# A change to a kernel

A Trainium2 kernel in raw Bass. Each change is traced through the code before it is run; then its result is given, and at the end why.

## The inputs

From the reference program:

~~~python
kernel_name = 'mk_metaformer_d2_conv_nchw256_r4_5c0ffc'
~~~

The reference program's inputs, by name, type and shape:

~~~text
x: float32 [4, 64, 56, 56]
L0_conv_conv1_w: float32 [16, 64]
L0_conv_bn_gamma: float32 [16]
L0_conv_bn_beta: float32 [16]
L0_conv_bn_mean: float32 [16]
L0_conv_bn_var: float32 [16]
L0_conv_conv2_w: float32 [196, 16]
L0_conv_conv2_b: float32 [196]
L0_ffn_gate_w: float32 [64, 16]
L0_ffn_gate_b: float32 [16]
L0_ffn_w1: float32 [16, 64, 128]
L0_ffn_w2: float32 [16, 64, 128]
L0_ffn_w3: float32 [16, 128, 64]
L1_conv_S1s: float32 [48, 64, 3, 3]
L1_conv_S2s: float32 [6, 72, 64]
L1_conv_U1s: float32 [6, 8, 64]
L1_conv_U2s: float32 [432, 64, 3, 3]
L1_conv_bias: float32 [64]
L1_ffn_U_i: float32 [64, 64]
L1_ffn_V_i: float32 [64, 64]
L1_ffn_b_i: float32 [64]
L1_ffn_U_f: float32 [64, 64]
L1_ffn_V_f: float32 [64, 64]
L1_ffn_b_f: float32 [64]
L1_ffn_U_c: float32 [64, 64]
L1_ffn_V_c: float32 [64, 64]
L1_ffn_b_c: float32 [64]
L1_ffn_U_o: float32 [64, 64]
L1_ffn_V_o: float32 [64, 64]
L1_ffn_b_o: float32 [64]
~~~

## The kernel

This version passes the check below. Parts that the changes do not touch are left out, as marked.

~~~python
import concourse.bass as bass
from concourse import mybir
from contextlib import ExitStack
F32 = mybir.dt.float32
F16 = mybir.dt.float16
I32 = mybir.dt.int32
U32 = mybir.dt.uint32
ACT = mybir.ActivationFunctionType
ALU = mybir.AluOpType
AX = mybir.AxisListType
B, C, H, W = 4, 64, 56, 56
Q = B // 2
TOK = Q * W
K7, PAD7 = 7, 3
G, GC, CR = 4, 16, 16
E, HID = 16, 128
TERMS, RANK = 6, 8
LR = TERMS * RANK
LK = RANK * 9
HALF = W // 2
LN_C_EPS, LN_T_EPS, BN_EPS = 1e-6, 1e-5, 1e-5
RSQRT_MAGIC = 1597463007
NEWTON = 3
CMHALF, C15, CONE, CZERO, CHALF = range(5)
LEAD = 4
LAG = 5
XN_ROWS = PAD7 + H + LEAD
N3_TOP = 4
N3_ROWS = N3_TOP + H + 3
X_ROWS = H + LAG
TAPS = [(i, j0, n) for i in range(K7) for j0, n in ((0, 4), (4, 3))]
NT = len(TAPS)
EG = 2
NG = E // EG
MEAN_AT = (0, 1)
CONV1_AT = 0
VAR_AT = (3, 4)
RSB_AT = (8, 9)
TAP_AT = [2, 5, 6, 7, 10, 14] + list(range(15, 23))
LOGIT_AT, DUP_AT = 11, 12
GATE_AT = ("12b", "13a", "14a", "14a", "15b", "16b", "17b", "18b", "19b")
DT_AT = 20
EX0, EXP = 23, 3
CONV_AT = [EX0 + 1 + EXP * k for k in range(9)]
OUT3_AT, RES3_AT, OUT2_AT = 49, 50, 51
PRODUCTS = 4 + 2 * 3
PRE1_AT = {6: (0,), 7: (1,), 13: (2, 3), 14: (4,), 15: (5,), 16: (6,), 17: (7,), 18: (8,), 19: (9,)}
PRE0_AT = {50: (0, 1), 51: (2, 3), 52: (4, 5), 53: (6, 7), 54: (8, 9)}
def build_program(nc, x, conv1_w, bn_gamma, bn_beta, bn_mean, bn_var, conv2_w, conv2_b, gate_w, gate_b,
                  w1, w2, w3, S1s, S2s, U1s, U2s, conv_bias, U_i, V_i, b_i, U_c, V_c, b_c, U_o, V_o, b_o, out):
    with ExitStack() as ctx:
        def sb(name, shape, dt=F32):
            return ctx.enter_context(nc.sbuf_tensor(name, shape, dt))
        def pb(name):
            return ctx.enter_context(nc.psum_tensor(name, [128, 512], F32))
        def sem(name):
            return ctx.enter_context(nc.semaphore(name))
        X = sb("X", [128, X_ROWS, Q, W])
        XN = sb("XN", [128, XN_ROWS, Q, W + 2 * PAD7])
        N3 = sb("N3", [128, N3_ROWS, Q, W + 2])
        SL = sb("SL", [128, 4, Q, W])
        XC = sb("XC", [128, 4, Q, W])
        SQ = sb("SQ", [128, 4, Q, W])
        VE = sb("VE", [TOK, 4, 2])
        RS_Y = sb("RS_Y", [TOK, 4, 2])
        RS_T = sb("RS_T", [TOK, 4, 2])
        RS_V = sb("RS_V", [TOK, 4, 2])
        RSE = sb("RSE", [TOK, 4, 2, C])
        RSB = sb("RSB", [128, 4, Q, W])
        CST = sb("CST", [128, 5])
# ... lines 71 to 76 left out
        REP = sb("REP", [33, 128])
        W2T = sb("W2T", [33, G * K7 * K7])
        BNV = sb("BNV", [CR, 4])
        BNT = sb("BNT", [CR, 4])
        BNS = sb("BNS", [CR, 2])
        BN = sb("BN", [96, 2])
        PM3 = sb("PM3", [96, 3, 2])
        PM = sb("PM", [128, 2])
        MHI = sb("MHI", [128, 1])
        MLO = sb("MLO", [128, 1])
# ... lines 87 to 90 left out
        WT = sb("WT", [128, K7 * K7, 2, G, GC], F16)
        RED = sb("RED", [128, TOK], F16)
        REDF = sb("REDF", [128, TOK])
        PROD = sb("PROD", [128, NT, 4 * TOK])
        WM = sb("WM", [128, 2, 2, E, HID], F16)
        W3 = sb("W3", [128, E, C])
        GW = sb("GW", [128, 2, E])
        GB = sb("GB", [1, 2, E])
        SEL = sb("SEL", [64, 2, E, HID], F16)
        DP = sb("DP", [64, TOK], F16)
        DH = sb("DH", [2 * E, TOK], F16)
        XS = sb("XS", [128, 2 * TOK], F16)
        XH = sb("XH", [128, 2 * TOK], F16)
        LG = sb("LG", [TOK, 2, E])
        MX = sb("MX", [TOK, 2, 8])
        NMX = sb("NMX", [TOK, 2])
        IX = sb("IX", [TOK, 2, 8], U32)
        IXF = sb("IXF", [TOK, 2, 8])
        EX = sb("EX", [TOK, 2, E])
        DM = sb("DM", [TOK, 2, 2, E])
        D1 = sb("D1", [TOK, 2, E])
        DS = sb("DS", [TOK, 2])
        DR = sb("DR", [TOK, 2])
        DD = sb("DD", [TOK, 2, E])
        IOTI = sb("IOTI", [TOK, E], I32)
        IOT = sb("IOT", [TOK, E])
        TH = sb("TH", [128, EG * 2 * TOK])
        UU = sb("UU", [128, EG * 2 * TOK])
        VV = sb("VV", [128, EG * 2 * TOK])
        HD = sb("HD", [128, EG, 2, TOK])
# ... lines 121 to 124 left out
        WC = sb("WC", [128, 9, 128])
        CB = sb("CB", [128, 1])
        UW = sb("UW", [128, 2, 3, 2, C])
        VF = sb("VF", [128, 3, C])
        VH = sb("VH", [128, 3, C], F16)
        VW = sb("VW", [128, 3, 2, C], F16)
        BW = sb("BW", [1, 3, 2, C])
        ONE = sb("ONE", [1, 2 * TOK])
        HIST = sb("HIST", [128, W, B])
        HHI = sb("HHI", [128, W, B], F16)
        HLO = sb("HLO", [128, W, B], F16)
        SCAN = [sb(f"SCAN{k}", [128, B, 6]) for k in range(2)]
        TO = sb("TO", [128, 2, B])
        OUT = sb("OUT", [128, Q, W])
        ID = sb("ID", [128, 128])
        IDUP = sb("IDUP", [128, 2, 128])
        MEAN = sb("MEAN", [128, 128])
        MEAN2 = sb("MEAN2", [128, 2])
        GATES = [pb(f"GATES{k}") for k in range(2)]
        CT = pb("CT")
        TAPB = pb("TAPB")
        H1B = pb("H1B")
        H2B = pb("H2B")
        DB = pb("DB")
        YB = pb("YB")
        STATE = CT[:, 0:24].rearrange("z (s b k) -> z s b k", s=2, k=3)
        TC = CT[:, 32:36]
# ... lines 152 to 165 left out
        N_X = 2 * Q
# ... lines 167 to 169 left out
        XI = X[:, 0:H].rearrange("z h q w -> z q h w")
        out_v = out.rearrange("(q p) c h w -> p c h q w", p=2)
        def col(v):
            return v.rearrange("(a b) -> a b", b=1)
        def row(v):
            return v.rearrange("(a b) -> a b", a=1)
# ... lines 176 to 192 left out
        w_loads += [(BW[:, k, m, :], row(v)) for k, v in enumerate((b_c, b_i, b_o)) for m in range(2)]
        counted = [s[n] for n in names
                   if n not in "ld_x ld_w set_pool set_dve set_pe dve_link mean_set rep_set".split() and n[:4] != "lead"]
        @block.sync
        def _(sp):
            for c in counted:
                sp.sem_inc(c, 16 if c is ostored else 1)
            sp.wait_ge(set_pool, 5)
            for k, (dst, src) in enumerate(w_loads):
                sp.dma_start(dst, src).then_inc(ld_w, 16)
            with sp.Fori(0, H) as r:
                sp.wait_ge(oadd_done, 1 + 2 * r + 2)
                for p in range(2):
                    sp.dma_start(out_v[p, :, r, :, :], OUT[64 * p:64 * p + 64, :, :]).then_inc(ostored, 16)
            sp.wait_ge(ostored, 16 + 32 * H)
        def const(k, like):
            shape = list(like.shape)
            c = CST[0:shape[0], k:k + 1]
            for _ in range(len(shape) - 2):
                c = c.unsqueeze(1)
            return c.broadcast_to(shape)
        def keep(pool, dst, src):
            return pool.tensor_tensor(dst, src, const(CONE, src), ALU.mult)
        def rsqrt(pool, y, t, nv, v, done, base):
            pool.tensor_tensor(nv, v, const(CMHALF, v), ALU.mult).then_inc(done, 1)
            pool.tensor_scalar(y.bitcast(I32), v.bitcast(I32), -0.5, float(RSQRT_MAGIC), ALU.mult, ALU.add).then_inc(done, 1)
            n = 2
            for _ in range(NEWTON):
# ... lines 221 to 224 left out
                pool.wait_ge(done, base + n + 2)
                pool.tensor_tensor(t, t, const(C15, t), ALU.add).then_inc(done, 1)
                pool.wait_ge(done, base + n + 3)
                pool.tensor_tensor(y, y, t, ALU.mult).then_inc(done, 1)
# ... lines 229 to 233 left out
        RSN = 4 + 4 * NEWTON
        ACC = NT + 3
        def next_inputs(pool, j, lstm):
            pool.wait_ge(pre0_done, 1 + j)
            if lstm:
                pool.wait_ge(pre1_done, 1 + j - LAG + 1)
            pool.tensor_tensor(XN4[:, :, :], XC[:, 3], RSB[:, 3], ALU.mult).then_inc(xn4_done, 1)
# ... lines 241 to 253 left out
        def pool_row(pool, j, involution, lstm):
            if lstm:
                pool.wait_ge(res4n_done, 1 + j)
                pool.wait_ge(oadd_done, 1 + 2 * (j - LAG))
                keep(pool, RES4[:, :, :], RES4_NEXT[:, :, :]).then_inc(res4_done, 1)
            pool.wait_ge(ve_done, 1 + 2 * j + 2)
            pool.wait_ge(rsb_done, 1 + 2 * j)
            rsqrt(pool, RS_Y[:, :, :], RS_T[:, :, :], RS_V[:, :, :], VE[:, :, :], rs_step, 1 + RSN * j)
            pool.wait_ge(rsc_done, 1 + 2 * j + 2)
            pool.wait_ge(logit_done, 1 + j)
            if involution:
                pool.tensor_tensor(XN[:, j + (LEAD + PAD7), :, PAD7:PAD7 + W], XC[:, 0], RSB[:, 0], ALU.mult)
            pool.tensor_tensor(XN2[:, :].rearrange("z (q w) -> z q w", q=Q), XC[:, 1], RSB[:, 1], ALU.mult)
            pool.tensor_tensor(N3[:, j + (N3_TOP - 2), :, 1:1 + W], XC[:, 2], RSB[:, 2], ALU.mult).then_inc(xn_done, 1)
            if lstm:
                pool.wait_ge(res4_done, 1 + j - LAG + 1)
            keep(pool, RES4_NEXT[:, :, :], SL[:, 3]).then_inc(res4n_done, 1)
            if not involution:
                next_inputs(pool, j, lstm)
            if involution:
                a = ACC * j
                for g, (_, _, n) in enumerate(TAPS):
                    if g:
                        pool.wait_ge(prod_done, 1 + NT * j + g + 1)
                        pool.wait_ge(acc_step, 1 + a + g - 1)
                        pool.tensor_tensor(PROD[:, 0, 0:n * TOK], PROD[:, 0, 0:n * TOK], PROD[:, g, 0:n * TOK],
                                           ALU.add).then_inc(acc_step, 1)
                    if g == NT // 2:
                        next_inputs(pool, j, lstm)
                pool.wait_ge(acc_step, 1 + a + NT - 1)
                pool.tensor_tensor(PROD[:, 0, 0:2 * TOK], PROD[:, 0, 0:2 * TOK], PROD[:, 0, 2 * TOK:4 * TOK],
                                   ALU.add).then_inc(acc_step, 1)
                pool.wait_ge(acc_step, 1 + a + NT)
                pool.tensor_tensor(PROD[:, 0, 0:TOK], PROD[:, 0, 0:TOK], PROD[:, 0, TOK:2 * TOK],
                                   ALU.add).then_inc(acc_step, 1)
                pool.wait_ge(acc_step, 1 + a + NT + 1)
                pool.tensor_tensor(PROD[:, 0, 0:TOK], PROD[:, 0, 0:TOK],
                                   X[:, j, :, :].rearrange("z q w -> z (q w)"), ALU.add).then_inc(acc_step, 1)
            if lstm:
                out_half(pool, j, 0, (acc_step, 1 + ACC * j + NT + 2) if involution else (xn4_done, 1 + j + 1))
            pool.wait_ge(slot2_done, 1 + j + 1)
            if involution:
                pool.wait_ge(acc_step, 1 + ACC * j + NT + 2)
                keep(pool, SL[:, 1], PROD[:, 0, 0:TOK].rearrange("z (q w) -> z q w", q=Q)).then_inc(acc_step, 1)
                pool.tensor_copy(SL[:, 0], X[:, j + LAG, :, :]).then_inc(slot1_done, 1)
            else:
                keep(pool, SL[:, 1], const(CZERO, SL[:, 1])).then_inc(slot1_done, 1)
            if lstm:
                out_half(pool, j, 1, (slot1_done, 1 + j + 1))
        @block.gpsimd
        def _(pool):
            pool.memset(W1C[:, :, :, :], 0.0).then_inc(set_pool, 1)
            pool.memset(W2T[:, :], 0.0).then_inc(set_pool, 1)
            pool.memset(GW[:, :, :], 0.0).then_inc(set_pool, 1)
            for k, v in ((CMHALF, -0.5), (C15, 1.5), (CONE, 1.0), (CZERO, 0.0), (CHALF, 0.5)):
                last = pool.memset(CST[:, k:k + 1], v)
            last.then_inc(set_pool, 1)
            pool.memset(UW[:, :, :, :, :], 0.0).then_inc(set_pool, 1)
            pool.memset(ID[:, :], 0.0).then_inc(set_pool, 1)
            pool.wait_ge(set_pool, 6)
            pool.affine_select(out=ID[:, :], in_=ID[:, :], compare_op=ALU.not_equal, fill=1.0, base=0,
                               pattern=[[-1, 128]], channel_multiplier=1).then_inc(set_pool, 1)
            pool.memset(PM3[:, :, :], 1.0).then_inc(set_pool, 1)
            pool.wait_ge(set_pool, 8)
            pool.affine_select(out=PM3[:, :, :], in_=PM3[:, :, :], compare_op=ALU.is_ge, fill=0.0, base=0,
                               pattern=[[-32, 3], [-CR, 2]], channel_multiplier=1).then_inc(set_pool, 1)
            pool.wait_ge(set_pool, 9)
            pool.affine_select(out=PM3[:, :, :], in_=PM3[:, :, :], compare_op=ALU.is_ge, fill=0.0, base=CR - 1,
                               pattern=[[32, 3], [CR, 2]], channel_multiplier=-1).then_inc(set_pool, 1)
            pool.iota(IOTI[:, :], pattern=[[1, E]], base=0, channel_multiplier=0).then_inc(set_pool, 1)
            pool.memset(N3[:, :, :, :], 0.0).then_inc(set_pool, 1)
            pool.memset(SL[:, :, :, :], 0.0).then_inc(set_pool, 1)
            pool.memset(X[:, H:X_ROWS], 0.0).then_inc(set_pool, 1)
            pool.wait_ge(ld_w, 16 * len(w_loads))
            pool.tensor_scalar(BNT[:, 0:1], BNV[:, 3:4], BN_EPS, None, ALU.add).then_inc(set_pool, 1)
            pool.memset(BNT[:, 1:2], -0.5).then_inc(set_pool, 1)
            pool.wait_ge(set_pool, 16)
            pool.tensor_tensor(BNT[:, 2:3], BNT[:, 0:1], BNT[:, 1:2], ALU.pow).then_inc(set_pool, 1)
            pool.wait_ge(ld_x, 16 * N_X)
            pool.tensor_copy(SL[:, 0], X[:, LEAD, :, :]).then_inc(lead_xn, 1)
            pool.wait_ge(lead_ve, 1)
            rsqrt(pool, RS_Y[:, :, :], RS_T[:, :, :], RS_V[:, :, :], VE[:, :, :], lead_rs, 0)
            pool.wait_ge(lead_rsc, 2)
            pool.wait_ge(set_dve, 1)
            for i in range(LEAD):
                pool.tensor_tensor(XN[:, i + PAD7, :, PAD7:PAD7 + W], XC[:, i], RSB[:, i], ALU.mult).then_inc(lead_xn, 1)
            with pool.Fori(0, LAG) as j:
                pool_row(pool, j, True, False)
            with pool.Fori(LAG, H) as j:
                pool_row(pool, j, True, True)
            with pool.Fori(H, H + LAG) as j:
                pool_row(pool, j, False, True)
        def act_fill(act, j, t, involution):
            if t == MEAN_AT[1] + 1:
                act.wait_ge(xc_done, 1 + j + 1)
                act.activation(SQ[:, :, :, :], XC[:, :, :, :], ACT.Square).then_inc(sq_done, 1)
            if t == VAR_AT[1]:
                act.wait_ge(var_done, 1 + j + 1)
                act.wait_ge(rs_step, 1 + RSN * j)
                vb = H2B[0:TOK, 0:8].rearrange("z (s p) -> z s p", s=4)
                for k, eps in ((0, LN_C_EPS), (1, LN_T_EPS)):
                    act.activation(VE[:, k:4:2], vb[:, k:4:2], ACT.Copy, bias=eps).then_inc(ve_done, 1)
            for k in range(2):
                if t == RSB_AT[k]:
                    act.wait_ge(rsb_done, 1 + 2 * j + k + 1)
                    if k == 0:
                        act.wait_ge(xn4_done, 1 + j)
                    act.activation(RSB[:, 2 * k:2 * k + 2].rearrange("z s q w -> z (s q w)"),
                                   (H2B, YB)[k][:, 0:2 * TOK], ACT.Copy).then_inc(rsc_done, 1)
            if t == CONV1_AT and involution:
                act.wait_ge(conv1_done, 1 + j + 1)
                act.wait_ge(redlo_done, 1 + j)
                act.wait_ge(tap_done, 1 + NT * j)
                for dst, a in ((RED, 0), (REDF, 64)):
                    act.activation(dst[a:96, :], TAPB[a:96, 0:TOK], ACT.Relu, scale=BN[a:96, 0:1], bias=BN[a:96, 1:2])\
                        .then_inc(relu_done, 1)
            if t == DUP_AT + 1:
                act.wait_ge(dup_done, 1 + j + 1)
                act.activation(XS[0:64, :], H1B[0:64, 0:2 * TOK], ACT.Copy).then_inc(xhi_done, 1)
                act.activation(XH[64:128, :], H1B[64:128, 0:2 * TOK], ACT.Copy).then_inc(xhi_done, 1)
            if t == LOGIT_AT + 3:
                act.wait_ge(ngmax_done, 1 + j + 1)
                for p in range(2):
                    act.activation(EX[:, p, :], LG[:, p, :], ACT.Exp, bias=NMX[:, p:p + 1]).then_inc(exp_done, 1)
            if t == DT_AT:
                act.wait_ge(dT_done, 1 + j + 1)
                act.wait_ge(db_done, 1 + NG * j)
                for dst in (DP, DH):
                    act.activation(dst[0:2 * E, :], DB[0:2 * E, 0:TOK], ACT.Copy).then_inc(dp_step, 1)
            k, r = divmod(t - EX0, EXP)
            if r == 0 and 0 <= k < NG:
                act.wait_ge(h1_done, 1 + NG * j + k + 1)
                act.activation(TH[:, :], H1B[:, 0:EG * 2 * TOK], ACT.Tanh, scale=0.5).then_inc(tanh_done, 1)
        def act_row(act, j, involution, lstm):
            for t in range(W):
                if lstm:
                    n = (j - LAG) * W + t
                    c, w = divmod(t, HALF)
                    act.wait_ge(gates_done, 1 + n + 1)
                    act.activation(SCAN[t % 2][:, :, 1:4], gi[c][:, w, :, :], ACT.Tanh).then_inc(gact_done, 1)
                    act.activation(TO[:, t % 2, :], go[c][:, w, :], ACT.Tanh).then_inc(oact_done, 1)
                    act.wait_ge(cell_done, 1 + n + 1)
                    act.activation(TC, STATE[:, t % 2, :, 2], ACT.Tanh, scale=0.5).then_inc(tc_done, 1)
                act_fill(act, j, t, involution)
        @block.scalar
        def _(act):
            for p in range(2):
                for q in range(Q):
                    act.dma_start(XI[64 * p:64 * p + 64, q], x_dram[p, :, q, :].rearrange("c (h w) -> c h w", h=H))\
                        .then_inc(ld_x, 16)
            act.wait_ge(lead_xc, 1)
            act.activation(SQ[:, :, :, :], XC[:, :, :, :], ACT.Square).then_inc(lead_sq, 1)
            act.wait_ge(lead_var, 1)
            act.activation(VE[:, :, :], H2B[0:TOK, 0:8].rearrange("z (s p) -> z s p", s=4), ACT.Copy, bias=LN_C_EPS)\
                .then_inc(lead_ve, 1)
            act.wait_ge(lead_rsb, 1)
            for k in range(2):
                act.activation(RSB[:, 2 * k:2 * k + 2].rearrange("z s q w -> z (s q w)"), (H2B, YB)[k][:, 0:2 * TOK],
                               ACT.Copy).then_inc(lead_rsc, 1)
            act.wait_ge(set_dve, 3)
            with act.Fori(0, LAG) as j:
                act_row(act, j, True, False)
            with act.Fori(LAG, H) as j:
                act_row(act, j, True, True)
            with act.Fori(H, H + LAG) as j:
                act_row(act, j, False, True)
        def window(row_j, i, j0, n):
            a = XN[:, row_j + i, :, j0:j0 + W]
            return bass.AP(a.tensor, a.offset, [a.ap[0], [1, n], a.ap[1], a.ap[2]])
        GAT = len(GATE_AT)
        def gating(dve, j, k):
            if k:
                dve.wait_ge(gat_step, 1 + GAT * j + k)
            logits = DB[0:TOK, 0:2 * E].rearrange("z (p e) -> z p e", p=2)
            pair = [TOK, 2, 2, E]
            if k == 0:
                dve.wait_ge(logit_done, 1 + j + 1)
                dve.tensor_copy(LG[:, :, :], logits)
                for p in range(2):
                    last = dve.max(MX[:, p, :], logits[:, p, :])
            elif k == 1:
                dve.tensor_scalar(NMX[:, :], MX[:, :, 0], -1.0, None, ALU.mult).then_inc(ngmax_done, 1)
                for p in range(2):
                    last = dve.max_index(IX[:, p, :], MX[:, p, :], LG[:, p, :])
            elif k == 2:
                last = dve.tensor_copy(IXF[:, :, :], IX[:, :, :])
            elif k == 3:
                last = dve.tensor_tensor(DM[:, :, :, :], IOT[:, :].unsqueeze(1).unsqueeze(1).broadcast_to(pair),
                                         IXF[:, :, 0:2].rearrange("z p m -> z m p").unsqueeze(3).broadcast_to(pair),
                                         ALU.is_equal)
            elif k == 4:
                dve.wait_ge(exp_done, 1 + 2 * j + 2)
                last = dve.tensor_tensor(DM[:, :, :, :], DM[:, :, :, :], EX[:, :, :].unsqueeze(1).broadcast_to(pair),
                                         ALU.mult)
            elif k == 5:
                last = dve.tensor_tensor(D1[:, :, :], DM[:, 0], DM[:, 1], ALU.add)
            elif k == 6:
                last = dve.tensor_reduce(DS[:, :], D1[:, :, :], AX.X, ALU.add)
            elif k == 7:
                last = dve.reciprocal(DR[:, :], DS[:, :])
            elif k == 8:
                dve.wait_ge(dT_done, 1 + j)
                last = dve.tensor_tensor(DD[:, :, :], D1[:, :, :], DR[:, :].unsqueeze(2).broadcast_to([TOK, 2, E]), ALU.mult)
            last.then_inc(gat_step, 1)
        def digits_rest(dve, j):
            dve.wait_ge(xhi_done, 1 + 2 * j + 2)
            dve.tensor_tensor(XS[64:128, :], H1B[64:128, 0:2 * TOK], XH[64:128, :], ALU.subtract).then_inc(xslo_done, 1)
        def dve_fill_a(dve, j, t, involution):
            if t == MEAN_AT[1] + 1:
                dve.wait_ge(mean_done, 1 + j + 1)
                dve.wait_ge(xn4_done, 1 + j)
                dve.tensor_tensor(XC[:, :, :, :].rearrange("z s q w -> z (s q w)"),
                                  SL[:, :, :, :].rearrange("z s q w -> z (s q w)"), H1B[:, 0:4 * TOK], ALU.subtract)\
                    .then_inc(xc_done, 1)
            if involution and t - 1 in TAP_AT:
                g = TAP_AT.index(t - 1)
                i, j0, n = TAPS[g]
                dve.wait_ge(tap_done, 1 + NT * j + g + 1)
                dve.tensor_tensor(PROD[:, g, 0:n * TOK].rearrange("z (k q w) -> z k q w", k=n, q=Q),
                                  TAPB[:, 0:n * TOK].rearrange("z (k q w) -> z k q w", k=n, q=Q),
                                  window(j, i, j0, n), ALU.mult).then_inc(prod_done, 1)
            for k in range(GAT):
                if GATE_AT[k] == f"{t}a":
                    gating(dve, j, k)
                    if k == 2:
                        digits_rest(dve, j)
            k, r = divmod(t - EX0, EXP)
            if r == 2 and 0 <= k < NG:
                dve.wait_ge(tanh_done, 1 + NG * j + k + 1)
                dve.wait_ge(v_done, 1 + NG * j + k)
                dve.scalar_tensor_tensor(out=UU[:, :], in0=TH[:, :], scalar=1.0, in1=H1B[:, 0:EG * 2 * TOK],
                                         op0=ALU.add, op1=ALU.mult).then_inc(u_done, 1)
            if r == 0 and 0 <= k - 1 < NG:
                dve.wait_ge(h2_done, 1 + NG * j + k)
                dve.wait_ge(u_done, 1 + NG * j + k)
                dve.wait_ge(hd_done, 1 + NG * j + k - 1)
                dve.tensor_tensor(VV[:, :], UU[:, :], H2B[:, 0:EG * 2 * TOK], ALU.mult).then_inc(v_done, 1)
            if r == 1 and 0 <= k - 1 < NG:
                dve.wait_ge(db_done, 1 + NG * j + k)
                dve.wait_ge(v_done, 1 + NG * j + k)
                dve.wait_ge(w3_done, 1 + NG * j + k - 1)
                dve.tensor_tensor(HD[:, :, :, :].rearrange("z e p n -> z (e p n)"), VV[:, :], DB[:, 0:EG * 2 * TOK],
                                  ALU.mult).then_inc(hd_done, 1)
        def dve_fill_b(dve, j, t, involution):
            if t == CONV1_AT + 1 and involution:
                dve.wait_ge(relu_done, 1 + 2 * j + 2)
                dve.tensor_tensor(RED[64:96, :], REDF[64:96, :], RED[64:96, :], ALU.subtract).then_inc(redlo_done, 1)
            for k in range(GAT):
                if GATE_AT[k] == f"{t}b":
                    gating(dve, j, k)
            if t == DT_AT + 1:
                dve.wait_ge(dp_step, 1 + 3 * j + 2)
                dve.tensor_tensor(DP[32:64, :], DB[0:32, 0:TOK], DH[:, :], ALU.subtract).then_inc(dp_step, 1)
        def dve_end(dve, j, t):
            if t == OUT3_AT:
                dve.wait_ge(conv_done, 1 + j + 1)
                dve.wait_ge(res4n_done, 1 + j + 1)
                dve.scalar_tensor_tensor(out=SL[:, 3], in0=TAPB[:, 0:TOK].rearrange("z (q w) -> z q w", q=Q),
                                         scalar=CB[:, 0:1], in1=RES3[:, :, :], op0=ALU.add, op1=ALU.add)\
                    .then_inc(slot3_done, 1)
            if t == RES3_AT:
                dve.wait_ge(slot3_done, 1 + j + 1)
                dve.tensor_copy(RES3[:, :, :], SL[:, 2]).then_inc(res3_done, 1)
            if t == OUT2_AT:
                dve.wait_ge(w3_done, 1 + NG * (j + 1))
                dve.wait_ge(res3_done, 1 + j + 1)
                dve.tensor_tensor(SL[:, 2], SL[:, 1], YB[:, 0:TOK].rearrange("z (q w) -> z q w", q=Q), ALU.add)\
                    .then_inc(slot2_done, 1)
        def dve_row(dve, j, involution, lstm):
            for t in range(W):
                if lstm:
                    n = (j - LAG) * W + t
                    sc = SCAN[t % 2]
                dve_fill_a(dve, j, t, involution)
                if lstm:
                    dve.wait_ge(gact_done, 1 + n + 1)
                    dve.wait_ge(hc_done, 1 + n)
                    flat = sc[:, :, :].rearrange("z b k -> z (b k)")
                    dve.tensor_tensor_scan(STATE[:, t % 2, :, :].rearrange("z b k -> z (b k)"), flat[:, 0:6 * B:2],
                                           flat[:, 1:6 * B:2], 0.0, op0=ALU.mult, op1=ALU.add).then_inc(cell_done, 1)
                dve_fill_b(dve, j, t, involution)
                dve_end(dve, j, t)
                if lstm:
                    dve.wait_ge(tc_done, 1 + n + 1)
                    dve.wait_ge(oact_done, 1 + n + 1)
                    for dst, done in ((HHI, hhi_done), (HIST, h_done)):
                        dve.scalar_tensor_tensor(out=dst[:, t, :], in0=TO[:, t % 2, :], scalar=1.0, in1=TC,
                                                 op0=ALU.add, op1=ALU.mult).then_inc(done, 1)
                    dve.wait_ge(h_done, 1 + n + 1)
                    dve.tensor_tensor(HLO[:, t, :], HIST[:, t, :], HHI[:, t, :], ALU.subtract).then_inc(hlo_done, 1)
                    dve.scalar_tensor_tensor(out=SCAN[(t + 1) % 2][:, :, 5], in0=HIST[:, t, :], scalar=0.5,
                                             in1=STATE[:, t % 2, :, 2], op0=ALU.mult, op1=ALU.mult).then_inc(hc_done, 1)
                    if t == HALF - 1:
                        dve.wait_ge(ocopy_done, 1 + 4 * (j - LAG))
                    if t == W - 1:
                        dve.wait_ge(ocopy_done, 1 + 4 * (j - LAG) + 2)
        @block.vector
        def _(dve):
            dve.memset(XN[:, :, :, :], 0.0).then_inc(set_dve, 1)
            step = [0]
            def link(ins):
                step[0] += 1
                ins.then_inc(setup_step, 1)
                dve.wait_ge(setup_step, step[0])
# ... lines 558 to 567 left out
            for tile_, v in ((REP, 0.0), (PM, 1.0), (MHI, 0.0), (MLO, 0.0), (SEL, 0.0), (DP, 0.0), (RES3, 0.0),
                             (HIST, 0.0), (HHI, 0.0), (HLO, 0.0), (ONE, 1.0), (SCAN[0], 0.0), (SCAN[1], 0.0), (WC, 0.0), (IDUP, 0.0), (TH, 0.0), (RED, 1.0)):
                link(dve.memset(tile_[:], v))
            link(dve.memset(STATE, 0.0))
            for k in range(2):
                link(dve.memset(SCAN[k][:, :, 4:5], 1.0))
            dve.wait_ge(set_pool, 17)
# ... lines 575 to 623 left out
            for p in range(2):
                h = slice(64 * p, 64 * p + 64)
                link(dve.tensor_scalar(WC[h, 0:8, h], H1B[h, 0:8 * C].rearrange("z (k c) -> z k c", k=8),
                                       1.0 / (2 * TERMS), None, ALU.mult))
                dve.tensor_scalar(WC[h, 8, h], H2B[h, 0:C], 1.0 / (2 * TERMS), None, ALU.mult).then_inc(set_dve, 1)
            with dve.Fori(0, LAG) as j:
                dve_row(dve, j, True, False)
            with dve.Fori(LAG, H) as j:
                dve_row(dve, j, True, True)
            with dve.Fori(H, H + LAG) as j:
                dve_row(dve, j, False, True)
# ... lines 635 to 651 left out
        RS_BANKS = (H2B, YB)
        def variances(pe, a, b):
            for k in range(a, b):
                last = pe.matmul(H2B[0:TOK, 2 * k:2 * k + 2], SQ[:, k].rearrange("z q w -> z (q w)"), MEAN2[:, :],
                                 start=True, stop=True, skip_group_check=True)
            return last
        def spread_rs(pe, a, b):
            for k in range(a, b):
                last = pe.matmul(RS_BANKS[k // 2][:, (k % 2) * TOK:(k % 2 + 1) * TOK], RSE[:, k].rearrange("z p c -> z (p c)"),
                                 ID[0:TOK, 0:TOK], start=True, stop=True, skip_group_check=True)
            return last
        def pe_fill(pe, j, t, involution, lstm):
            if t == CONV1_AT and involution:
                pe.wait_ge(slot3_done, 1 + j)
                pe.matmul(TAPB[0:96, 0:TOK], W1C[:, :, :, :].rearrange("z r p o -> z (r p o)"),
                          XN[:, j + PAD7, :, PAD7:PAD7 + W], start=True, stop=True).then_inc(conv1_done, 1)
            for k in range(2):
                if t == MEAN_AT[k]:
                    if k == 0:
                        pe.wait_ge(slot1_done, 1 + j)
                        pe.wait_ge(slot2_done, 1 + j)
                        pe.wait_ge(slot3_done, 1 + j)
                        pe.wait_ge(u_done, 1 + NG * j)
                    n = 2 * k * TOK
                    last = pe.matmul(H1B[:, n:n + 2 * TOK], MEAN[:, :],
# ... lines 677 to 690 left out
            if t == LOGIT_AT:
                pe.wait_ge(xn_done, 1 + j + 1)
                pe.wait_ge(hd_done, 1 + NG * j)
                pe.matmul(DB[0:TOK, 0:2 * E], ONE[0:1, 0:TOK], GB[0:1, :, :].rearrange("z p e -> z (p e)"),
                          start=True, stop=False, skip_group_check=True)
                pe.matmul(DB[0:TOK, 0:2 * E], XN2[:, :], GW[:, :, :].rearrange("z p e -> z (p e)"), start=False, stop=True,
                          skip_group_check=True).then_inc(logit_done, 1)
            if lstm:
                for k in PRE1_AT.get(t, ()):
                    if k == 0:
                        pe.wait_ge(oact_done, 1 + (j - LAG) * W)
                    last = prefill(pe, 1, k)
                    if k == PRODUCTS - 1:
                        last.then_inc(pre1_done, 1)
            if t == DT_AT:
                pe.wait_ge(gat_step, 1 + GAT * (j + 1))
                pe.matmul(DB[0:2 * E, 0:TOK], DD[:, :, :].rearrange("z p e -> z (p e)"), ID[0:TOK, 0:TOK], start=True,
                          stop=True, skip_group_check=True).then_inc(dT_done, 1)
            if involution and t in TAP_AT:
                g = TAP_AT.index(t)
                if g == 0:
                    pe.wait_ge(redlo_done, 1 + j + 1)
                    pe.wait_ge(relu_done, 1 + 2 * j + 2)
                i, j0, n = TAPS[g]
                pe.wait_ge(prod_done, 1 + NT * j + g)
                for m in range(n):
                    last = pe.matmul(TAPB[:, m * TOK:(m + 1) * TOK],
                                     WT[:, i * K7 + j0 + m].rearrange("z p g c -> z (p g c)"), RED[:, :],
                                     start=(m == 0), stop=True, skip_group_check=True)
                last.then_inc(tap_done, 1)
# ... lines 721 to 723 left out
                    last = pe.matmul(H1B[:, p * TOK:(p + 1) * TOK], IDUP[:, p, :], XN2[:, :], start=True, stop=True,
                                     skip_group_check=True)
                last.then_inc(dup_done, 1)
            k, r = divmod(t - EX0, EXP)
            if r == 0 and 0 <= k < NG:
                if k == 0:
                    pe.wait_ge(xslo_done, 1 + j + 1)
                    pe.wait_ge(xhi_done, 1 + 2 * j + 2)
                pe.wait_ge(u_done, 1 + NG * j + k)
                expert_in(pe, H1B, 0, k).then_inc(h1_done, 1)
            if r == 1 and 0 <= k < NG:
                pe.wait_ge(v_done, 1 + NG * j + k)
                expert_in(pe, H2B, 1, k).then_inc(h2_done, 1)
            if r == 2 and 0 <= k < NG:
                pe.wait_ge(hd_done, 1 + NG * j + k)
                if k == 0:
                    pe.wait_ge(dp_step, 1 + 3 * j + 3)
                spread_weights(pe, k, 0)
            if r == 0 and 0 <= k - 1 < NG:
                spread_weights(pe, k - 1, 1).then_inc(db_done, 1)
            if r == 2 and 0 <= k - 1 < NG:
                pe.wait_ge(hd_done, 1 + NG * j + k)
                if k == 1:
                    pe.wait_ge(slot2_done, 1 + j)
                for m in range(EG):
                    for p in range(2):
# ... lines 750 to 765 left out
            for k in PRE0_AT.get(t, ()):
                if k == 0:
                    pe.wait_ge(xn4_done, 1 + j + 1)
                    if lstm:
                        pe.wait_ge(oact_done, 1 + (j - LAG) * W + HALF)
                last = prefill(pe, 0, k)
                if k == PRODUCTS - 1:
                    last.then_inc(pre0_done, 1)
        def spread_weights(pe, k, m):
            for p in range(2):
                last = pe.matmul(DB[:, (2 * m + p) * TOK:(2 * m + p + 1) * TOK], SEL[:, p, EG * k + m, :], DP[:, :],
                                 start=(m == 0 and p == 0), stop=True, skip_group_check=True)
            return last
        def expert_in(pe, bank, which, k):
            for m in range(EG):
                for part in range(2):
                    last = pe.matmul(bank[:, m * 2 * TOK:(m + 1) * 2 * TOK], WM[:, which, part, EG * k + m, :], XS[:, :],
                                     start=(m == 0 and part == 0), stop=(part == 1), skip_group_check=True)
            return last
        def pe_row(pe, j, involution, lstm):
            for t in range(W):
                if lstm:
                    n = (j - LAG) * W + t
                    c, w = divmod(t, HALF)
                    for digits, done in ((HHI, hhi_done), (HLO, hlo_done)):
                        h = digits[:, (t - 1) % W, :]
                        pe.wait_ge(done, 1 + n)
                        pe.matmul(go[c][:, w, :], VW[:, 2].rearrange("z m c -> z (m c)"), h, start=False, stop=True,
                                  skip_group_check=True)
                        pe.matmul(gi[c][:, w, :, 0:3:2], VW[:, 0].rearrange("z m c -> z (m c)"),
                                  h.unsqueeze(2).broadcast_to([128, B, 2]), start=False, stop=True, skip_group_check=True)
                        last = pe.matmul(gi[c][:, w, :, 1], VW[:, 1].rearrange("z m c -> z (m c)"), h, start=False,
                                         stop=True, skip_group_check=True)
                    last.then_inc(gates_done, 1)
                pe_fill(pe, j, t, involution, lstm)
        @block.tensor
        def _(pe):
            pe.wait_ge(mean_set, 1)
            pe.wait_ge(ld_x, 16 * N_X)
            pe.matmul(H1B[:, 0:4 * TOK], MEAN[:, :], X[:, 0:LEAD].rearrange("z s q w -> z (s q w)"), start=True, stop=True)\
                .then_inc(lead_mean, 1)
            pe.wait_ge(lead_sq, 1)
            variances(pe, 0, LEAD).then_inc(lead_var, 1)
            pe.wait_ge(set_pool, 7)
            pe.wait_ge(lead_rs, RSN)
            spread_rs(pe, 0, LEAD).then_inc(lead_rsb, 1)
            pe.wait_ge(rep_set, 1)
            pe.matmul(DB[:, 0:G * K7 * K7], REP[:, :], W2T[:, :], start=True, stop=True, skip_group_check=True)
            pe.matmul(DB[0:96, 256:258], REP[0:CR, 0:96], BNS[:, :], start=True, stop=True, skip_group_check=True)\
                .then_inc(set_pe, 1)
            pe.wait_ge(ld_w, 16 * len(w_loads))
            pe.wait_ge(lead_xc, 1)
            pe.wait_ge(lead_rsc, 2)
            for k in range(9):
                bank, a = (H1B, C * k) if k < 8 else (H2B, 0)
                for p in range(2):
                    o = bank[64 * p:64 * p + 64, a:a + C]
                    last = pe.matmul(o, S1[:, :, k], U1[:, :], start=True, stop=False, skip_group_check=True)
                    for m in range(4):
                        last = pe.matmul(o, U2[:, m, :, k], S2[:, m, :], start=False, stop=(m == 3), skip_group_check=True)
            last.then_inc(set_pe, 1)
            pe.wait_ge(set_dve, 3)
            pe.wait_ge(lead_xn, 1 + LEAD)
            with pe.Fori(0, LAG) as j:
                pe_row(pe, j, True, False)
            with pe.Fori(LAG, H) as j:
                pe_row(pe, j, True, True)
            with pe.Fori(H, H + LAG) as j:
                pe_row(pe, j, False, True)
_INS = ["x", "L0_conv_conv1_w", "L0_conv_bn_gamma", "L0_conv_bn_beta", "L0_conv_bn_mean", "L0_conv_bn_var",
# ... lines 836 to 839 left out
def kernel(**inputs):
# ... lines 841 to 846 left out
    for name in _INS:
        a = _np.ascontiguousarray(inputs[name])
        arrays[f"in_{name}_dram"] = a
        args.append(nc.dram_tensor(f"in_{name}_dram", a.shape, _mybir.dt.from_np(a.dtype), kind="ExternalInput").ap())
    args.append(nc.dram_tensor("out_0_dram", (B, C, H, W), F32, kind="ExternalOutput").ap())
# ... lines 852 to 855 left out
~~~

## The check

Each version is built for the chip and then run in the instruction-level simulator with its race detector on. The run must end, and the outputs must be finite and agree with the reference within bounds. A version can fail by a data race, a semaphore race, a deadlock, NaN or inf, wrong values, a read of memory that it has not written, or a refusal by the build. The simulator fills memory that was never written with NaN and refuses most reads of bytes that still belong to an earlier tile.

## Change 1, to the kernel above

~~~diff
--- before.py
+++ after.py
@@ -37,6 +37,7 @@
 VAR_AT = (3, 4)
 RSB_AT = (8, 9)
 TAP_AT = [2, 5, 6, 7, 10, 14] + list(range(15, 23))
+LEAD_TAP_AT = list(range(2, 8)) + [10, 11] + list(range(15, 21))
 LOGIT_AT, DUP_AT = 11, 12
 GATE_AT = ("12b", "13a", "14a", "14a", "15b", "16b", "17b", "18b", "19b")
 DT_AT = 20
@@ -193,10 +194,11 @@
         w_loads += [(BW[:, k, m, :], row(v)) for k, v in enumerate((b_c, b_i, b_o)) for m in range(2)]
         counted = [s[n] for n in names
                    if n not in "ld_x ld_w set_pool set_dve set_pe dve_link mean_set rep_set".split() and n[:4] != "lead"]
+        first_pass = (h1_done, h2_done, db_done, tanh_done, u_done, v_done, hd_done, w3_done)
         @block.sync
         def _(sp):
             for c in counted:
-                sp.sem_inc(c, 16 if c is ostored else 1)
+                sp.sem_inc(c, 16 if c is ostored else 1 + NG if c in first_pass else 1)
             sp.wait_ge(set_pool, 5)
             for k, (dst, src) in enumerate(w_loads):
                 sp.dma_start(dst, src).then_inc(ld_w, 16)
@@ -205,6 +207,12 @@
                 for p in range(2):
                     sp.dma_start(out_v[p, :, r, :, :], OUT[64 * p:64 * p + 64, :, :]).then_inc(ostored, 16)
             sp.wait_ge(ostored, 16 + 32 * H)
+        def tap_at(lstm):
+            return TAP_AT if lstm else LEAD_TAP_AT
+        def tap_bank(g, lstm):
+            return TAPB if lstm or g % 2 == 0 else GATES[1]
+        def h1_bank(k, lstm):
+            return H1B if lstm or k % 2 == 0 else CT
         def const(k, like):
             shape = list(like.shape)
             c = CST[0:shape[0], k:k + 1]
@@ -343,7 +351,7 @@
                 pool_row(pool, j, True, True)
             with pool.Fori(H, H + LAG) as j:
                 pool_row(pool, j, False, True)
-        def act_fill(act, j, t, involution):
+        def act_fill(act, j, t, involution, lstm, experts):
             if t == MEAN_AT[1] + 1:
                 act.wait_ge(xc_done, 1 + j + 1)
                 act.activation(SQ[:, :, :, :], XC[:, :, :, :], ACT.Square).then_inc(sq_done, 1)
@@ -381,10 +389,12 @@
                 for dst in (DP, DH):
                     act.activation(dst[0:2 * E, :], DB[0:2 * E, 0:TOK], ACT.Copy).then_inc(dp_step, 1)
             k, r = divmod(t - EX0, EXP)
-            if r == 0 and 0 <= k < NG:
+            if r == 0 and 0 <= k < NG and experts:
                 act.wait_ge(h1_done, 1 + NG * j + k + 1)
-                act.activation(TH[:, :], H1B[:, 0:EG * 2 * TOK], ACT.Tanh, scale=0.5).then_inc(tanh_done, 1)
-        def act_row(act, j, involution, lstm):
+                if not lstm:
+                    act.wait_ge(u_done, 1 + NG * j + k)
+                act.activation(TH[:, :], h1_bank(k, lstm)[:, 0:EG * 2 * TOK], ACT.Tanh, scale=0.5).then_inc(tanh_done, 1)
+        def act_row(act, j, involution, lstm, experts=True):
             for t in range(W):
                 if lstm:
                     n = (j - LAG) * W + t
@@ -394,7 +404,7 @@
                     act.activation(TO[:, t % 2, :], go[c][:, w, :], ACT.Tanh).then_inc(oact_done, 1)
                     act.wait_ge(cell_done, 1 + n + 1)
                     act.activation(TC, STATE[:, t % 2, :, 2], ACT.Tanh, scale=0.5).then_inc(tc_done, 1)
-                act_fill(act, j, t, involution)
+                act_fill(act, j, t, involution, lstm, experts)
         @block.scalar
         def _(act):
             for p in range(2):
@@ -411,7 +421,9 @@
                 act.activation(RSB[:, 2 * k:2 * k + 2].rearrange("z s q w -> z (s q w)"), (H2B, YB)[k][:, 0:2 * TOK],
                                ACT.Copy).then_inc(lead_rsc, 1)
             act.wait_ge(set_dve, 3)
-            with act.Fori(0, LAG) as j:
+            with act.Fori(0, 1) as j:
+                act_row(act, j, True, False, experts=False)
+            with act.Fori(1, LAG) as j:
                 act_row(act, j, True, False)
             with act.Fori(LAG, H) as j:
                 act_row(act, j, True, True)
@@ -458,30 +470,32 @@
         def digits_rest(dve, j):
             dve.wait_ge(xhi_done, 1 + 2 * j + 2)
             dve.tensor_tensor(XS[64:128, :], H1B[64:128, 0:2 * TOK], XH[64:128, :], ALU.subtract).then_inc(xslo_done, 1)
-        def dve_fill_a(dve, j, t, involution):
+        def dve_fill_a(dve, j, t, involution, lstm, experts):
             if t == MEAN_AT[1] + 1:
                 dve.wait_ge(mean_done, 1 + j + 1)
                 dve.wait_ge(xn4_done, 1 + j)
                 dve.tensor_tensor(XC[:, :, :, :].rearrange("z s q w -> z (s q w)"),
                                   SL[:, :, :, :].rearrange("z s q w -> z (s q w)"), H1B[:, 0:4 * TOK], ALU.subtract)\
                     .then_inc(xc_done, 1)
-            if involution and t - 1 in TAP_AT:
-                g = TAP_AT.index(t - 1)
+            if involution and t - 1 in tap_at(lstm):
+                g = tap_at(lstm).index(t - 1)
                 i, j0, n = TAPS[g]
                 dve.wait_ge(tap_done, 1 + NT * j + g + 1)
                 dve.tensor_tensor(PROD[:, g, 0:n * TOK].rearrange("z (k q w) -> z k q w", k=n, q=Q),
-                                  TAPB[:, 0:n * TOK].rearrange("z (k q w) -> z k q w", k=n, q=Q),
+                                  tap_bank(g, lstm)[:, 0:n * TOK].rearrange("z (k q w) -> z k q w", k=n, q=Q),
                                   window(j, i, j0, n), ALU.mult).then_inc(prod_done, 1)
             for k in range(GAT):
                 if GATE_AT[k] == f"{t}a":
                     gating(dve, j, k)
                     if k == 2:
                         digits_rest(dve, j)
+            if not experts:
+                return
             k, r = divmod(t - EX0, EXP)
             if r == 2 and 0 <= k < NG:
                 dve.wait_ge(tanh_done, 1 + NG * j + k + 1)
                 dve.wait_ge(v_done, 1 + NG * j + k)
-                dve.scalar_tensor_tensor(out=UU[:, :], in0=TH[:, :], scalar=1.0, in1=H1B[:, 0:EG * 2 * TOK],
+                dve.scalar_tensor_tensor(out=UU[:, :], in0=TH[:, :], scalar=1.0, in1=h1_bank(k, lstm)[:, 0:EG * 2 * TOK],
                                          op0=ALU.add, op1=ALU.mult).then_inc(u_done, 1)
             if r == 0 and 0 <= k - 1 < NG:
                 dve.wait_ge(h2_done, 1 + NG * j + k)
@@ -504,7 +518,7 @@
             if t == DT_AT + 1:
                 dve.wait_ge(dp_step, 1 + 3 * j + 2)
                 dve.tensor_tensor(DP[32:64, :], DB[0:32, 0:TOK], DH[:, :], ALU.subtract).then_inc(dp_step, 1)
-        def dve_end(dve, j, t):
+        def dve_end(dve, j, t, experts):
             if t == OUT3_AT:
                 dve.wait_ge(conv_done, 1 + j + 1)
                 dve.wait_ge(res4n_done, 1 + j + 1)
@@ -517,14 +531,17 @@
             if t == OUT2_AT:
                 dve.wait_ge(w3_done, 1 + NG * (j + 1))
                 dve.wait_ge(res3_done, 1 + j + 1)
-                dve.tensor_tensor(SL[:, 2], SL[:, 1], YB[:, 0:TOK].rearrange("z (q w) -> z q w", q=Q), ALU.add)\
-                    .then_inc(slot2_done, 1)
-        def dve_row(dve, j, involution, lstm):
+                if experts:
+                    dve.tensor_tensor(SL[:, 2], SL[:, 1], YB[:, 0:TOK].rearrange("z (q w) -> z q w", q=Q), ALU.add)\
+                        .then_inc(slot2_done, 1)
+                else:
+                    dve.tensor_copy(SL[:, 2], SL[:, 1]).then_inc(slot2_done, 1)
+        def dve_row(dve, j, involution, lstm, experts=True):
             for t in range(W):
                 if lstm:
                     n = (j - LAG) * W + t
                     sc = SCAN[t % 2]
-                dve_fill_a(dve, j, t, involution)
+                dve_fill_a(dve, j, t, involution, lstm, experts)
                 if lstm:
                     dve.wait_ge(gact_done, 1 + n + 1)
                     dve.wait_ge(hc_done, 1 + n)
@@ -532,7 +549,7 @@
                     dve.tensor_tensor_scan(STATE[:, t % 2, :, :].rearrange("z b k -> z (b k)"), flat[:, 0:6 * B:2],
                                            flat[:, 1:6 * B:2], 0.0, op0=ALU.mult, op1=ALU.add).then_inc(cell_done, 1)
                 dve_fill_b(dve, j, t, involution)
-                dve_end(dve, j, t)
+                dve_end(dve, j, t, experts)
                 if lstm:
                     dve.wait_ge(tc_done, 1 + n + 1)
                     dve.wait_ge(oact_done, 1 + n + 1)
@@ -568,7 +585,6 @@
             for tile_, v in ((REP, 0.0), (PM, 1.0), (MHI, 0.0), (MLO, 0.0), (SEL, 0.0), (DP, 0.0), (RES3, 0.0),
                              (HIST, 0.0), (HHI, 0.0), (HLO, 0.0), (ONE, 1.0), (SCAN[0], 0.0), (SCAN[1], 0.0), (WC, 0.0), (IDUP, 0.0), (TH, 0.0), (RED, 1.0)):
                 link(dve.memset(tile_[:], v))
-            link(dve.memset(STATE, 0.0))
             for k in range(2):
                 link(dve.memset(SCAN[k][:, :, 4:5], 1.0))
             dve.wait_ge(set_pool, 17)
@@ -626,8 +642,13 @@
                 link(dve.tensor_scalar(WC[h, 0:8, h], H1B[h, 0:8 * C].rearrange("z (k c) -> z k c", k=8),
                                        1.0 / (2 * TERMS), None, ALU.mult))
                 dve.tensor_scalar(WC[h, 8, h], H2B[h, 0:C], 1.0 / (2 * TERMS), None, ALU.mult).then_inc(set_dve, 1)
-            with dve.Fori(0, LAG) as j:
+            with dve.Fori(0, 1) as j:
+                dve_row(dve, j, True, False, experts=False)
+            with dve.Fori(1, LAG) as j:
                 dve_row(dve, j, True, False)
+            dve.wait_ge(u_done, 1 + NG * LAG)
+            dve.memset(STATE, 0.0).then_inc(set_dve, 1)
+            dve.wait_ge(set_dve, 4)
             with dve.Fori(LAG, H) as j:
                 dve_row(dve, j, True, True)
             with dve.Fori(H, H + LAG) as j:
@@ -660,7 +681,7 @@
                 last = pe.matmul(RS_BANKS[k // 2][:, (k % 2) * TOK:(k % 2 + 1) * TOK], RSE[:, k].rearrange("z p c -> z (p c)"),
                                  ID[0:TOK, 0:TOK], start=True, stop=True, skip_group_check=True)
             return last
-        def pe_fill(pe, j, t, involution, lstm):
+        def pe_fill(pe, j, t, involution, lstm, experts):
             if t == CONV1_AT and involution:
                 pe.wait_ge(slot3_done, 1 + j)
                 pe.matmul(TAPB[0:96, 0:TOK], W1C[:, :, :, :].rearrange("z r p o -> z (r p o)"),
@@ -706,15 +727,15 @@
                 pe.wait_ge(gat_step, 1 + GAT * (j + 1))
                 pe.matmul(DB[0:2 * E, 0:TOK], DD[:, :, :].rearrange("z p e -> z (p e)"), ID[0:TOK, 0:TOK], start=True,
                           stop=True, skip_group_check=True).then_inc(dT_done, 1)
-            if involution and t in TAP_AT:
-                g = TAP_AT.index(t)
+            if involution and t in tap_at(lstm):
+                g = tap_at(lstm).index(t)
                 if g == 0:
                     pe.wait_ge(redlo_done, 1 + j + 1)
                     pe.wait_ge(relu_done, 1 + 2 * j + 2)
                 i, j0, n = TAPS[g]
-                pe.wait_ge(prod_done, 1 + NT * j + g)
+                pe.wait_ge(prod_done, 1 + NT * j + g - (1 if g and not lstm else 0))
                 for m in range(n):
-                    last = pe.matmul(TAPB[:, m * TOK:(m + 1) * TOK],
+                    last = pe.matmul(tap_bank(g, lstm)[:, m * TOK:(m + 1) * TOK],
                                      WT[:, i * K7 + j0 + m].rearrange("z p g c -> z (p g c)"), RED[:, :],
                                      start=(m == 0), stop=True, skip_group_check=True)
                 last.then_inc(tap_done, 1)
@@ -724,13 +745,13 @@
                     last = pe.matmul(H1B[:, p * TOK:(p + 1) * TOK], IDUP[:, p, :], XN2[:, :], start=True, stop=True,
                                      skip_group_check=True)
                 last.then_inc(dup_done, 1)
-            k, r = divmod(t - EX0, EXP)
+            k, r = divmod(t - EX0, EXP) if experts else (-EXP, 0)
             if r == 0 and 0 <= k < NG:
                 if k == 0:
                     pe.wait_ge(xslo_done, 1 + j + 1)
                     pe.wait_ge(xhi_done, 1 + 2 * j + 2)
-                pe.wait_ge(u_done, 1 + NG * j + k)
-                expert_in(pe, H1B, 0, k).then_inc(h1_done, 1)
+                pe.wait_ge(u_done, 1 + NG * j + k - (1 if k and not lstm else 0))
+                expert_in(pe, h1_bank(k, lstm), 0, k).then_inc(h1_done, 1)
             if r == 1 and 0 <= k < NG:
                 pe.wait_ge(v_done, 1 + NG * j + k)
                 expert_in(pe, H2B, 1, k).then_inc(h2_done, 1)
@@ -782,7 +803,7 @@
                     last = pe.matmul(bank[:, m * 2 * TOK:(m + 1) * 2 * TOK], WM[:, which, part, EG * k + m, :], XS[:, :],
                                      start=(m == 0 and part == 0), stop=(part == 1), skip_group_check=True)
             return last
-        def pe_row(pe, j, involution, lstm):
+        def pe_row(pe, j, involution, lstm, experts=True):
             for t in range(W):
                 if lstm:
                     n = (j - LAG) * W + t
@@ -797,7 +818,7 @@
                         last = pe.matmul(gi[c][:, w, :, 1], VW[:, 1].rearrange("z m c -> z (m c)"), h, start=False,
                                          stop=True, skip_group_check=True)
                     last.then_inc(gates_done, 1)
-                pe_fill(pe, j, t, involution, lstm)
+                pe_fill(pe, j, t, involution, lstm, experts)
         @block.tensor
         def _(pe):
             pe.wait_ge(mean_set, 1)
@@ -826,7 +847,9 @@
             last.then_inc(set_pe, 1)
             pe.wait_ge(set_dve, 3)
             pe.wait_ge(lead_xn, 1 + LEAD)
-            with pe.Fori(0, LAG) as j:
+            with pe.Fori(0, 1) as j:
+                pe_row(pe, j, True, False, experts=False)
+            with pe.Fori(1, LAG) as j:
                 pe_row(pe, j, True, False)
             with pe.Fori(LAG, H) as j:
                 pe_row(pe, j, True, True)
~~~

### Trace

1. The hunks, in order.
- `LEAD_TAP_AT` is added: six, two and six entries, 14 = NT.
- `first_pass` makes eight semaphores (h1, h2, db, tanh, u, v, hd, w3) start at 1 + NG = 9.
- `tap_at`, `tap_bank` (TAPB/GATES[1]) and `h1_bank` (H1B/CT) are helpers.
- ACT: tanh is skipped in row 0, reads `h1_bank`, and gains a `u_done` wait. The lead loop splits into 0..1 and 1..LAG.
- DVE: taps read `tap_bank`, the expert steps are skipped in row 0, and `OUT2_AT` copies SL[:,1].
- DVE: the STATE memset moves behind the lead rows, with `set_dve` going to 4.
- PE: taps and `expert_in` alternate banks with waits loosened by one, and row 0 skips the experts.

2. Do the counts match? Row 0 now posts none of the eight, and each starts at 9. Row 1 formerly began at 1 + 8 = 9. DVE at `OUT2_AT`, j=0, waits for `w3_done` >= 9, which holds. Row 1, k=0: `h1_done` >= 10 is met by its first post, and `v_done` >= 9 holds. Last lead row j=4, k=7: u reaches 9 + 4*8 = 41, the value of `dve.wait_ge(u_done, 1 + NG * LAG)`. Counts close. SP posts each start value in one increment, and PE's `ld_w` wait follows SP's later DMAs, so no expert post can precede them.

3. Is skipping row 0's experts right in value? At j=0, SL[:,1] is the Pool memset zero; row 0 of the image enters slot 1 at the end of j=0. The slot-2 result of j=0 is normalised at j=1 into N3 index 1+2=3, the top padding row (N3_TOP=4). It must be zero, and 0 minus mean 0 gives 0. The old expert path on zero input gave Tanh(0), then (0+1)*0 = 0, so YB was 0. Copying SL[:,1] gives the same zero. The first real expert row is j=1, which keeps experts.

4. Waits that row 0 no longer gives. Row 1 `LOGIT_AT` writes DB after `hd_done` >= 9, already true. Row 0 readers of DB are ACT's DP/DH copies and DVE's subtraction at t=21. DVE waits `dp_step` for ACT's copies, then posts `slot2_done` at t=51, and PE row 1, t=0 waits `slot2_done` >= 2. The skill's PSUM page states a strict FIFO, and by its Vector page the next op waits for the pipe to drain when held; the later result itself comes 30 slots on, with awaited semaphores (`gat_step`, `slot3_done`, `res3_done`) between. The DB reuse is ordered.

5. H1B across row 0 to row 1: the readers are DVE's mean subtraction into XC, ACT's XS/XH copies and `digits_rest`. The last waits `xhi_done`, and both DVE reads sit before slot 2 on DVE, so the mean matmul of row 1 is behind all three. XS and XH in row 1 are rewritten after `dup_done` of row 1, later still. H2B and YB: row 0's last readers are ACT's RSB copies. Row 1's variances depend on SQ from the same ACT queue, although the wait itself lies in left-out lines. SL[:,2] in row 0 is overwritten after `res3_done`, and its mean read ended by `mean_done`. `dp_step`: ACT's row 1 posts follow `dT_done`, which follows DVE's row 1 gating, after its own row 0 post. All close.

6. Taps. Does a loosened wait let PE overwrite a live bank? g=0: TAPB after relu, with `prod_done` >= 1+14j. g=1: GATES[1] with `prod_done` >= 1+14j, so the previous row's g=13 was read. g=2: TAPB after one product, g=0. g=13: GATES[1] after 12 products, g=11 read. Each bank waits for its last reader. Width is 4*112=448 <= 512. `start=(m == 0)` clears the bank's bits, and later columns overwrite. DVE reads one bank while PE writes the other, so the two do not collide.

7. Does the earlier tap schedule deadlock? PE t=4 (g=2) needs product 0, DVE t=3, which needs only PE t=2. PE t=3 variances need SQ, from ACT t=2, from DVE t=2. PE t=11 needs `xn_done`, not later taps. PE t=15 (g=8) needs seven products, DVE t=11. PE t=20 first waits for all nine gates (DVE 19b), and DVE by then needs tap g=11, issued at PE t=18. Tap g=13 then needs product 11, DVE t=19. DVE t=21 reads g=13 before ACT's DP matters. No cycle. XN rows read are at most j+6, while Pool writes j+7 in row j. PROD's old contents are consumed before `slot1_done`, which PE awaits at t=0.

8. GATES[1] against the LSTM: `PRE1_AT` runs only under `lstm`, first at j=5, t=6. By then `slot3_done` and the products of row 4 are awaited. `PRE0_AT` runs in lead rows with `prefill(pe, 0, k)`. Whether it touches GATES[1] is in left-out lines; sizes speak for one bank per half: 28*4*3 + 28*4 = 448 floats. The two c=1 areas must restart every row, since later rows reuse them. The convolution's wait before TAPB is left out too; previously it had to await g=13, the last TAPB reader.

9. H1B/CT. k=1 writes CT columns 0..447 after `u_done` >= 1+8j, so the previous row's k=7 was read. k=2 writes H1B after u of k=0, which itself followed tanh of k=0. TH has one buffer: ACT's new wait `u_done` >= 1+8j+k requires u of k-1 before tanh k. ACT t=23+3k needs DVE t=22+3k, whose tanh is k-1: no cycle. UU is guarded by `v_done`. In row LAG, H1B alone resumes, its k=0 waiting for `u_done` >= 41.

10. Does CT data leak into STATE? DVE waits `u_done` >= 41, behind PE's last CT write and ACT's last CT read, memsets STATE in fp32, and waits `set_dve` >= 4. The known increments are 1 + 2 = 3, matching the existing waits for 3, then 4. Those waits passed before row 1 produced u, so no wait meets the wrong increment. TC is written by ACT after `cell_done` before its read. No matmul targets CT in printed LSTM code, so bits left set do not matter to ACT or DVE writes. Removing one `link` changes a Python-counted step consistently.

11. Legality: DVE `tensor_copy` SBUF to SBUF is fine; each new PSUM-reading op has one PSUM tensor input (`TH` and `UU` are in SBUF). `k, r = (-EXP, 0)` makes both expert branches false.

12. Nothing found breaks. The riskiest new access is `expert_in` into CT, which shares the bank with STATE; `dve.wait_ge(u_done, 1 + NG * LAG)` before the relocated memset closes it. The residue lies in the left-out `prefill` and convolution waits. The forecast is a pass.

Verdict before the run: it passes the check (chance of passing: 85 in 100).

### Result

The version passed the check.

## Why change 1 passed

A near version failed with a data race:

~~~text
RaceCondition: Single-core race (core 0)
WRITE(TH) without proper synchronization with prior op READ(TH) which is DVE instruction #152, but this WRITE is only synchronized with DVE instructions through #151.
Prior Instruction I-2461 : DVE TensorScalarPtr wait:S[v]>=R[DVE_tmp_2458] out=[dt.float32@UU_set:[[448, 128], [1, 448]]] in=[dt.float32@TH_set:[[448, 128], [1, 448]], 1, dt.float32@H1B_set:[[512, 128], [1, 448]]] op0=AluOpType.add reverse0=False op1=AluOpType.mult reverse1=False apply_transpose=False is_tensor_scalar_addr=False is_scalar_tensor_tensor=True is_tensor_tensor_scan=False negate_second_output=False  update:S[u]++1
[cut]
~~~

From that version to this one:

~~~diff
--- before.py
+++ after.py
@@ -392,4 +392,6 @@
             if r == 0 and 0 <= k < NG and experts:
                 act.wait_ge(h1_done, 1 + NG * j + k + 1)
+                if not lstm:
+                    act.wait_ge(u_done, 1 + NG * j + k)
                 act.activation(TH[:, :], h1_bank(k, lstm)[:, 0:EG * 2 * TOK], ACT.Tanh, scale=0.5).then_inc(tanh_done, 1)
         def act_row(act, j, involution, lstm, experts=True):
@@ -646,6 +648,6 @@
                 dve_row(dve, j, True, False)
             dve.wait_ge(u_done, 1 + NG * LAG)
-            dve.memset(STATE, 0.0).then_inc(cell_done, 1)
-            dve.wait_ge(cell_done, 1 + 1)
+            dve.memset(STATE, 0.0).then_inc(set_dve, 1)
+            dve.wait_ge(set_dve, 4)
             with dve.Fori(LAG, H) as j:
                 dve_row(dve, j, True, True)
~~~

The easiest place to break is `TH`, a single buffer. `pe.wait_ge(u_done, 1 + NG * j + k - (1 if k and not lstm else 0))` lets PE compute chunk k before DVE has finished `UU` of chunk k-1. `h1_done` then no longer tells ACT that `TH` is free. In the kernel before the change the full `u_done` wait on PE gave that order indirectly.

The passing version restores it with `act.wait_ge(u_done, 1 + NG * j + k)`. The near version lacks this line. Its message names DVE I-2461 reading `TH` beside `H1B`, and a write synchronised only through #151, one short of #152. The printed part of the message does not name the writer, but the only write of `TH` printed after setup is ACT's Tanh. The rule comes from the message: a write must be synchronised with the earlier read.

The other hunk closes a second fault, which the printed message does not report; it is read from the code. `cell_done` starts at 1, so the near version's memset makes it 2. ACT's first wait on `cell_done`, `1 + n + 1` with n=0, is also for 2, so it could pass before the scan and read `STATE` early. With `set_dve` going to 4, `cell_done` keeps its count.

The alternating banks also hold: CT's last read precedes the memset through `wait_ge(u_done, 1 + NG * LAG)`, and each tap bank waits for its previous product.

On a chip. No chip run of this version is shown, and a pass in the simulator leaves that open.

The trace in hindsight. The forecast was right. Step 9 decided it: it found that `TH` has one buffer and that the new `u_done` wait guards it. Step 10 closed the count by `set_dve`.

Step 4 is false in "awaited semaphores (`gat_step`, `slot3_done`, `res3_done`) between": the last gate is "19b", before t=21, so of the three DVE awaits only `slot3_done` and `res3_done` between t=21 and t=51. Its list of row 0 readers of DB also leaves out DVE's gating at "12b", which reads `logits`; that read comes before t=51 too, so the conclusion stands. Step 11 is false in "both expert branches": the printed PE code has five.

Step 5 leaned on left-out lines for the variances, step 8 for `prefill` and the convolution wait. The pass settles those doubts for the simulator.

To carry over. When a bank is doubled and the producer's wait is loosened by one, check every single buffer downstream that was protected only through that wait, here `TH`. When a one-time instruction posts a semaphore, check that its value does not meet a loop wait meant for the loop's own post.
